# A change to a kernel

A Trainium2 kernel in raw Bass. Each change is traced through the code before it is run; then its result is given, and at the end why.

## The inputs

From the reference program:

~~~python
kernel_name = 'mk_adj_ffn_d1_adj_r2_4bbfc5'
~~~

The reference program's inputs, by name, type and shape:

~~~text
x: float32 [10000, 128]
adj: float32 [10000, 10000]
L0_gnn_item_feat: float32 [10000, 128]
L0_gnn_W_item: float32 [128, 128]
L0_gnn_b_item: float32 [128]
L0_gnn_W_user: float32 [128, 128]
L0_gnn_b_user: float32 [128]
L0_ffn_gate_w: float32 [128, 8]
L0_ffn_gate_b: float32 [8]
L0_ffn_w1: float32 [8, 128, 512]
L0_ffn_b1: float32 [8, 512]
L0_ffn_w2: float32 [8, 512, 128]
L0_ffn_b2: float32 [8, 128]
~~~

## The kernel

This version passes the check below. Parts that the changes do not touch are left out, as marked.

~~~python
from contextlib import ExitStack
import concourse.bass as bass
from concourse import mybir
ALU = mybir.AluOpType
ACT = mybir.ActivationFunctionType
AX = mybir.AxisListType
F32 = mybir.dt.float32
F32R = mybir.dt.float32r
U32 = mybir.dt.uint32
HID = 128
USERS = 10000
ITEMS = 10000
TILES = 4
TP = 125
BLOCK = TILES * TP
BLOCKS = USERS // BLOCK
FULL = ITEMS // 128
REM = ITEMS - FULL * 128
PACK = 3 * REM
CHUNKS = FULL + 1
# ... lines 21 to 32 left out
EXPERTS = 8
# ... lines 34 to 41 left out
RANK = [r for r, units in enumerate(RANK_UNITS) for _ in units]
UNIT_AT = [sum(t * p for t, p in units[:k]) for units in RANK_UNITS for k in range(len(units))]
UNIT_END = [at + t * p for at, (t, p) in zip(UNIT_AT, UNIT_SHAPE)]
# ... lines 45 to 49 left out
RUN = 14
RUNS = 120
SLOTS_E = RUNS * RUN
assert SLOTS_E >= max(UNIT_END)
SLOTS = EXPERTS * SLOTS_E
EDGE = EXPERTS * RUN
assert max(RUNS, EDGE) <= TP
# ... lines 57 to 60 left out
REC = 132
C_GATE, C_RSTD, C_NB, C_TOK = 128, 129, 130, 131
# ... lines 63 to 66 left out
ALL_LANDED = BLOCKS // 2 * TILES * 16
EPS = 1e-5
CLIP = 1.0e4
# ... lines 70 to 84 stand in the diff
            return ctx.enter_context(nc.sbuf_tensor(name, shape, dt))
        def sem(name):
            return ctx.enter_context(nc.semaphore(name))
        cst_at = -(-nc.sbuf_base // 32) * 32
        cst = sb("cst", [128, NCONST])
        w_user_lo = nc.alloc_sbuf_tensor_at("w_user_lo", [128, HID], F32R, offset=cst_at + 4 * COLS["w_user"][0])
        tri = nc.alloc_sbuf_tensor_at("tri", [TP, TP], F32R, offset=cst_at + 4 * COLS["tri"][0])
        w_user_hi = sb("w_user_hi", [128, HID], F32R)
        def const(name, rows=128):
            a, b = COLS[name]
# ... lines 95 to 100 stand in the diff
        h_raw = nc.alloc_sbuf_tensor_at("h_raw", [128, CHUNKS * HID], F32, offset=h_at)
        raw_at = nc.sbuf_base
        raw = sb("raw", [128, RAW, GMAX * BLOCK])
        a_lo = nc.alloc_sbuf_tensor_at("a_lo", [128, RAW, GMAX * BLOCK], F32R, offset=raw_at)
        a_hi = sb("a_hi", [128, HI_RING, GMAX * BLOCK], F32R)
        zeros = h_raw[:, 0:RUN * REC]
        xb = sb("xb", [TP, TILES, HID])
        xT = sb("xT", [128, BLOCK])
        rows_at = -(-nc.sbuf_base // 32) * 32
        rows = sb("rows", [TP, TILES, HID])
        xlT_lo = nc.alloc_sbuf_tensor_at("xlT_lo", [128, BLOCK], F32R, offset=rows_at)
# ... lines 112 to 118 stand in the diff
        items = late[:, 0:2 * GMAX * HID].rearrange("p (r n) -> p r n", r=2)
        one = sb("one", [TP, 2])
        one_r = sb("one_r", [TP, 2], F32R)
        ones = one_r[:, 0:1].broadcast_to([TP, TP])
        counts = sb("counts", [TP, EXPERTS], F32R)
# ... lines 124 to 135 left out
        lg = sb("lg", [TP, TILES, EXPERTS])
# ... lines 137 to 150 left out
        tok = sb("tok", [TP, 2, TILES])
# ... lines 152 to 154 left out
        used = sb("used", [RUNS, EXPERTS])
        clear_runs = sb("clear_runs", [RUNS, EXPERTS], U32)
        cut_of = sb("cut_of", [EDGE, EXPERTS])
        begun = h_raw[0:EDGE, RUN * REC:RUN * REC + RUNS]
        edge, runs_begun, edge_no, edge_slot, taken = (sb(name, [EDGE, 1]) for name in
                                                       ("edge", "runs_begun", "edge_no", "edge_slot", "taken"))
        clear_edge = sb("clear_edge", [EDGE, 1], U32)
# ... lines 162 to 182 left out
        def in_h_lo(at, n):
            return h_lo[:, at:at + 2 * n].rearrange("p (r n) -> p r n", r=2)
# ... lines 185 to 195 left out
        lead = used[0:1, :]
        landed_at = sb("landed_at", [1, BODY], U32)
# ... lines 198 to 204 stand in the diff
        ps_count = bank[7][0:TP, 0:EXPERTS]
        ps_total = bank[7][0:TP, EXPERTS:2 * EXPERTS]
        ps_h = [ps_h0, ps_h1]
# ... lines 208 to 213 stand in the diff
        first_half_hi = sem("first_half_hi")
        zeros_set = sem("zeros_set")
# ... lines 216 to 222 left out
        set_up = sem("set_up")
# ... lines 224 to 244 left out
        users_done = sem("users_done")
        xT_loaded = sem("xT_loaded")
        gate_mean_set = sem("gate_mean_set")
        gate_mean_done = sem("gate_mean_done")
# ... lines 249 to 254 stand in the diff
        rstd_ready = sem("rstd_ready")
        norm_ready = sem("norm_ready")
# ... lines 257 to 261 left out
        dve_chain = sem("dve_chain")
# ... lines 263 to 287 left out
        class Chain:
            def __init__(self, eng, s, per):
                self.eng, self.s, self.per, self.n, self.base = eng, s, per, 0, 0
# ... lines 291 to 301 stand in the diff
                for q in range(2):
                    body(i, q)
# ... lines 304 to 310 left out
                step(n)
        def has(at, lag, first=EARLY):
# ... lines 313 to 318 stand in the diff
            return UNIT_SHAPE[n][1]
        def unit_cols(n):
# ... lines 321 to 333 left out
        def wait_on_pool(pool, s, n, cell=0):
            pool.wait_ge(s, n)
            return nc.gpsimd.tensor_tensor(carrier_pool[:, cell:cell + 1], one[:, 0:1], one[:, 0:1], ALU.add)
        block = ctx.enter_context(nc.Block())
        @block.sync
        def _(sp):
            def load_items(g):
                if g >= 2:
                    sp.wait_ge(h_product, g - 1)
                a = FIRST[g] * 128
                b = min(a + SIZES[g] * 128, ITEMS)
                sp.dma_start(items[:, g % 2, 0:b - a], items_t[:, a:b]).then_inc(items_loaded[g % 2], 16)
            def body(i, q):
                b = i * 2 + q
                fixed = isinstance(b, int)
                for g in range(GROUPS):
                    if not fixed or b > 0 or g >= RAW:
                        sp.wait_ge(lo_used, b * GROUPS + g - RAW + 1)
# ... lines 352 to 354 left out
                    adj_b = adj_m[b] if fixed else adj_m[bass.ds(b, 1), :, :].rearrange("o p n -> (o p) n")
                    half = 2 * BLOCK if fixed and b == 0 and g == 0 else 0
                    if half:
                        sp.dma_start(raw[:, 0, 0:half], adj_b[:, 0:half],
                                     max_dma_last_dim=16384).then_inc(first_half_loaded, 16)
                    sp.dma_start(raw[:, g % RAW, half:n], adj_b[:, a + half:a + n],
# ... lines 361 to 366 stand in the diff
                    if fixed and b == 0 and 2 <= g + 1 < GROUPS:
                        load_items(g + 1)
                        if g == 1:
                            sp.dma_start(cst[:, :], consts).then_inc(consts_loaded, 16)
            def pack_h():
                sp.wait_ge(set_up, 4)
                sp.wait_ge(h_lo_ready, GROUPS)
                cols = slice(FULL * HID, CHUNKS * HID)
                sp.dma_start(h_hi[REM:2 * REM, cols].bitcast(F32), h_lo[0:REM, cols].bitcast(F32)).then_inc(h_packed, 16)
                sp.dma_start(h_hi[2 * REM:PACK, cols].bitcast(F32), h_hi[0:REM, cols].bitcast(F32)).then_inc(h_packed, 16)
            sp.dma_start(gnn[:, 0:2 * HID], item_consts).then_inc(item_consts_loaded, 16)
            load_items(0)
            load_items(1)
            blocks(sp, body)
            sp.wait_ge(order_ready, 1)
            expert = [sp.value_load(order[0:1, 0:1], min_val=0, max_val=EXPERTS - 1)]
            def landed(n):
                return sp.value_load(landed_at[0:1, n:n + 1], min_val=ALL_OF_17, max_val=ALL_LANDED)
            enough = {n: landed(n) for n in range(EARLY, UNITS_E)}
            def load_w1(r):
                w1_e = w1[bass.ds(expert[r], 1), :, :].rearrange("o p n -> (o p) n")
                if r >= 2:
                    sp.wait_ge(w1_lo_ready, r - 1)
                sp.dma_start(wb1[:, r % 2, :], w1_e).then_inc(w1_loaded[r % 2], 16)
            def load_w2(r):
                w2_e = w2[bass.ds(expert[r], 1), :, :].rearrange("o p n -> (o p) n")
                if r >= 2:
                    sp.wait_ge(yT_ready, RANK_AT[r - 1])
                sp.dma_start(wb2[:, r % 2, :], w2_e).then_inc(w2_loaded[r % 2], 16)
            def load_rec(n):
                at, t = expert[RANK[n]] * SLOTS_E + UNIT_AT[n], tiles(n)
                if n >= BODY:
                    sp.wait_ge(yout_ready, n - BODY + 1)
                if n < EARLY:
                    sp.wait_ge(scattered[0], ALL_OF_17)
                    sp.wait_ge(scattered[1], ALL_OF_17 - TILES * 16)
                elif n in enough:
                    for q in range(2):
                        sp.wait_ge(scattered[q], enough[n])
                elif n < BODY:
                    for q in range(2):
                        sp.wait_ge(scattered[q], ALL_LANDED)
# ... lines 409 to 411 left out
            def store_last_x1():
                sp.wait_ge(x1_ready, BLOCKS)
                sp.dma_start(out[(BLOCKS - 1) * BLOCK:USERS, :].rearrange("(p j) d -> p j d", j=TILES),
                             rec[:, 1, :, 0:HID]).then_inc(stored, 16)
            sp.wait_ge(lo_used, (BLOCKS - 1) * GROUPS + RAW + weight_slots)
            load_w1(0)
            load_w2(0)
            sp.wait_ge(lo_used, (BLOCKS - 1) * GROUPS + RAW + early_slots)
            for n in range(UNITS):
                r, k = RANK[n], n - RANK_AT[RANK[n]]
                if n == UNITS_E:
                    store_last_x1()
                    sp.wait_ge(order_ready, 2)
# ... lines 425 to 438 left out
            sp.wait_ge(passed_on[0], BLOCKS // 2 * TILES * 16)
            sp.wait_ge(passed_on[1], (BLOCKS // 2 - 1) * TILES * 16)
            sp.wait_ge(stored, 16)
            for u in range(YRING):
                sp.wait_ge(sent[u], sum(tiles(n) for n in range(u, UNITS, YRING)) * 16)
        @block.scalar
        def _(act):
# ... lines 446 to 452 left out
            def load_xT(b):
                act.dma_start(xT[:, :], x_t[bass.ds(b, 1), :, :].rearrange("o p n -> (o p) n")).then_inc(xT_loaded, 16)
            def h_high(g):
# ... lines 456 to 458 left out
                last = nc.scalar.copy(h_hi[:, a:a + m], h_raw[:, a:a + m])
                if m < n:
                    last = nc.scalar.copy(h_hi[0:REM, a + m:a + n], h_raw[0:REM, a + m:a + n])
                last.then_inc(h_hi_ready, 1)
            def high(b, g):
                half = 2 * BLOCK if isinstance(b, int) and b == 0 and g == 0 else 0
                if half:
                    act.wait_ge(first_half_loaded, 16)
                    nc.scalar.copy(a_hi[:, 0, 0:half], raw[:, 0, 0:half]).then_inc(first_half_hi, 1)
                act.wait_ge(raw_loaded[g % RAW], loads(b, g))
                if not isinstance(b, int) or b > 0 or g >= HI_RING:
                    act.wait_ge(hi_used, b * GROUPS + g - HI_RING + 1)
                    act.wait_ge(lo_ready, b * GROUPS + g - HI_RING + 1)
                if g == HI_RING - 1 and (not isinstance(b, int) or b > 0):
                    act.wait_ge(lo_used, b * GROUPS)
                m, n = full_cols(g), group_cols(g)
                last = nc.scalar.copy(a_hi[:, g % HI_RING, half:m], raw[:, g % RAW, half:m])
                if m < n:
                    last = nc.scalar.copy(a_hi[0:PACK, g % HI_RING, m:n], raw[0:PACK, g % RAW, m:n])
                last.then_inc(hi_ready, 1)
            def take_gnn(n, q):
                act.wait_ge(lo_used, (n + 1) * GROUPS)
                if not isinstance(n, int) or n > 0:
# ... lines 482 to 487 stand in the diff
                    act.wait_ge(scattered[q], pairs * (TILES * 16))
                    act.wait_ge(passed_on[q], pairs * (TILES * 16))
                for half, turned in enumerate(ps_turn_last if is_last(n) else ps_turn):
                    last = nc.scalar.copy(rec[:, q, 2 * half:2 * half + 2, 0:HID], turned[:, :, 0:HID])
                last.then_inc(x1_ready, 1)
            def normalize_x(b):
                act.wait_ge(x_norm, b + 1)
                if not isinstance(b, int) or b > 0:
                    act.wait_ge(users_done, b)
# ... lines 497 to 499 left out
                last.then_inc(xl_ready, 1)
            def take_xl(b):
# ... lines 502 to 508 stand in the diff
                nc.scalar.activation(ex[:, :, :], lgm[:, :, :], ACT.Exp).then_inc(exp_done, 1)
            def body(i, q):
                b = i * 2 + q
                fixed = isinstance(b, int)
                for g in range(GROUPS):
                    high(b, g)
                    if fixed and b == 0 and g + 1 < GROUPS:
                        h_high(g + 1)
                    if fixed and b == 0 and g == 3:
                        act.wait_ge(consts_loaded, 16)
# ... lines 519 to 524 stand in the diff
                        exps(b - 2)
                    if g == 8 and not is_last(b):
                        act.wait_ge(xl_ready, b + 1)
# ... lines 528 to 534 stand in the diff
                    if g == 11:
                        take_xl(b)
                    if g == 13:
                        if not fixed or b > 0:
                            act.wait_ge(x1T_ready, b)
                        load_xT(b)
            load_x(0, 0)
            act.wait_ge(set_up, 1)
            nc.scalar.copy(carrier_act[:, :], one[0:1, 0:1]).then_inc(act_begun, 1)
# ... lines 544 to 547 left out
            def split_w1(r):
# ... lines 549 to 551 left out
                nc.scalar.copy(w1_hi[:, r % 2, :], wb1[:, r % 2, :]).then_inc(w1_hi_ready, 1)
            def normalize_slots(n):
# ... lines 554 to 557 left out
                for j in range(tiles(n)):
                    last = nc.scalar.activation(x2q[0:p, n % 2, j, :], recq[0:p, u, j, 0:HID], ACT.Identity,
                                                scale=recq[0:p, u, j, C_RSTD:C_RSTD + 1],
                                                bias=recq[0:p, u, j, C_NB:C_NB + 1])
                last.then_inc(x2q_ready, 1)
            def slots_high(n):
# ... lines 564 to 567 left out
                nc.scalar.copy(x2q_hi[:, n % 2, 0:m], ps_in[:, 0:m]).then_inc(x2q_hi_ready, 1)
# ... lines 569 to 607 left out
            def step(at):
                if at < UNITS and RANK[at] >= 2 and at == RANK_AT[RANK[at]]:
                    split_w1(RANK[at])
                if has(at, LAG_IN, 5):
                    slots_high(at - LAG_IN)
                if has(at, 0, 6):
                    normalize_slots(at)
                if has(at, LAG_MID, 4):
                    take_mid(at - LAG_MID)
                if has(at, LAG_Y, 3):
                    take_y(at - LAG_Y)
            steps(act, step)
# ... lines 620 to 633 stand in the diff
                dve.wait_ge(item_consts_loaded, 16)
                dve.wait_ge(h_product, g + 1)
                n, a = SIZES[g], FIRST[g] * HID
                m = n - 1 if g == GROUPS - 1 else n
                last = v.tensor_tensor(h_raw[:, a:a + m * HID].rearrange("p (c d) -> p c d", d=HID),
                                       ps_h[g % 2][:, 0:m * HID].rearrange("p (c d) -> p c d", d=HID),
                                       b_item.unsqueeze(1).broadcast_to([128, m, HID]), ALU.add)
                if m < n:
                    last = v.tensor_tensor(h_raw[0:REM, a + m * HID:a + n * HID], ps_h[g % 2][0:REM, m * HID:n * HID],
                                           b_item[0:REM, :], ALU.add)
                last.then_inc(h_biased, 1)
            def low(b, g):
                dve.wait_ge(hi_ready, b * GROUPS + g + 1)
                m, n = full_cols(g), group_cols(g)
                last = v.tensor_tensor(a_lo[:, g % RAW, 0:m], raw[:, g % RAW, 0:m],
                                       a_hi[:, g % HI_RING, 0:m].bitcast(F32), ALU.subtract)
                if m < n:
                    last = v.tensor_tensor(a_hi[2 * REM:PACK, g % HI_RING, m:n], raw[2 * REM:PACK, g % RAW, m:n],
                                           a_hi[2 * REM:PACK, g % HI_RING, m:n].bitcast(F32), ALU.subtract)
                last.then_inc(lo_ready, 1)
            def variance(rows_of, stats, means, out_var, own_chain, done):
                for j in range(TILES):
                    last = v.bn_stats(stats[:, j, :], rows_of[:, j, 0:HID])
                own_chain.did(last)
# ... lines 658 to 660 left out
                own_chain.link(last)
                v.tensor_scalar(out_var[:, :].unsqueeze(2), means[:, :, 1:2], EPS, None,
                                ALU.add).then_inc(done, 1)
# ... lines 664 to 668 left out
            def x_offset(b):
                dve.wait_ge(x_rstd, b + 1)
                if not isinstance(b, int) or b > 0:
                    dve.wait_ge(xl_ready, b)
                v.scalar_tensor_tensor(out=xnb[:, :].unsqueeze(2), in0=xmv[:, :, 0:1], scalar=-1.0,
                                       in1=xrs[:, :].unsqueeze(2), op0=ALU.mult,
                                       op1=ALU.mult).then_inc(x_norm, 1)
            def xl_low(b):
                dve.wait_ge(xlT_ready, b + 1)
                v.tensor_tensor(xlT_lo[:, :], ps_x[:, 0:BLOCK], xlT_hi[:, :].bitcast(F32),
                                ALU.subtract).then_inc(xlT_lo_ready, 1)
            def clear_packed():
                dve.wait_ge(consts_loaded, 16)
                for lo, hi in ((32, 64), (64, 128)):
                    v.tensor_scalar(h_hi[lo:hi, FULL * HID:CHUNKS * HID], ident[lo:hi, :], 0.0, None,
                                    ALU.mult).then_inc(set_up, 1)
            def split_users():
                dve.wait_ge(w_user_hi_ready, 1)
                v.tensor_tensor(w_user_lo[:, :], const("w_user"), w_user_hi[:, :].bitcast(F32),
                                ALU.subtract).then_inc(w_user_lo_ready, 1)
# ... lines 689 to 695 stand in the diff
                v.memset(colsT[:, 0:HID], 1.0 / HID).then_inc(gate_mean_set, 1)
# ... lines 697 to 706 stand in the diff
                variance(rec[:, q, :, :], st, mv, ve, x1_chain, var_ready)
            def x1_offset(n, q):
                dve.wait_ge(rstd_ready, n + 1)
                v.scalar_tensor_tensor(out=rec[:, q, :, C_NB:C_NB + 1], in0=mv[:, :, 0:1], scalar=-1.0,
                                       in1=rec[:, q, :, C_RSTD:C_RSTD + 1], op0=ALU.mult,
                                       op1=ALU.mult).then_inc(norm_ready, 1)
            def choose(n, q):
                chain.round(n)
                dve.wait_ge(x1_ready, n + 1)
# ... lines 716 to 723 stand in the diff
                chain.link(v.tensor_reduce(mx[:, :], lg[:, :, :], AX.X, ALU.max))
                v.tensor_tensor(lgm[:, :, :], lg[:, :, :], each(mx), ALU.subtract).then_inc(shifted, 1)
            def pick(n):
                dve.wait_ge(shifted, n + 1)
                chain.link(v.scalar_tensor_tensor(out=wmask[:, :, :], in0=lgm[:, :, :], scalar=0.0, in1=rev,
                                                  op0=ALU.is_ge, op1=ALU.mult))
                chain.link(v.tensor_reduce(best[:, :], wmask[:, :, :], AX.X, ALU.max))
                chain.link(v.tensor_tensor(oh[:, :, :], rev, each(best), ALU.is_equal))
                chain.did(v.tensor_copy(run[:, 0, :], oh[:, 0, :]))
                chain.link(v.tensor_tensor(run[:, 1, :], oh[:, 0, :], oh[:, 1, :], ALU.add))
                chain.link(v.tensor_tensor(run[:, 2, :], run[:, 1, :].bitcast(F32), oh[:, 2, :], ALU.add))
                v.tensor_tensor(run[:, 3, :], run[:, 2, :].bitcast(F32), oh[:, 3, :], ALU.add).then_inc(run_ready, 1)
            def find_unused():
                dve.wait_ge(total_done, 1)
                unused_chain.round(0)
                unused_chain.link(v.tensor_scalar(cut[:, :], ps_total, float(CAP), None, ALU.min))
                unused_chain.did(v.tensor_scalar(used[:, :], cut[0:RUNS, :], const("run_at", RUNS), BEYOND,
                                                 ALU.is_gt, ALU.mult))
                unused_chain.link(v.tensor_tensor(cut_of[:, :], cut[0:EDGE, :], const("edge_of", EDGE), ALU.mult))
                unused_chain.link(v.tensor_reduce(edge[:, :], cut_of[:, :], AX.X, ALU.add))
# ... lines 744 to 751 stand in the diff
                unused_chain.link(v.tensor_scalar(edge_slot[:, :], runs_begun[:, :], float(RUN),
                                                  const("edge_at", EDGE), ALU.mult, ALU.add))
# ... lines 754 to 760 stand in the diff
                return t.unsqueeze(2).broadcast_to([1, EXPERTS, EXPERTS])
            def scratch_at(at):
                def scratch(n):
                    at[0] += n
                    return h_raw[0:1, at[0] - n:at[0]]
                return scratch
            def note_landed(link, kept, late_unit, n):
                link(v.tensor_scalar(late_unit, const("unit_end", 1), kept, None, ALU.is_gt))
                v.tensor_scalar(landed_at[:, n:n + UNITS_E], late_unit, float(TILES * 16),
                                float(ALL_OF_17), ALU.mult, ALU.add).then_inc(order_ready, 1)
            def find_first():
# ... lines 772 to 777 left out
                first_chain.link(v.scalar_tensor_tensor(out=key, in0=cut[0:1, :], scalar=float(2 * EXPERTS),
                                                        in1=number, op0=ALU.mult, op1=ALU.add))
                first_chain.link(v.tensor_tensor(more, by_place(key), by_expert(key), ALU.is_ge))
                first_chain.link(v.tensor_reduce(rank, more, AX.X, ALU.add))
                first_chain.link(v.tensor_scalar(leads, rank, float(EXPERTS), None, ALU.is_equal))
                first_chain.did(v.tensor_scalar(lead[:, :], leads, BEYOND, None, ALU.mult))
                first_chain.did(v.tensor_tensor(of_e, leads, number, ALU.mult))
                first_chain.link(v.tensor_tensor(of_n, leads, cut[0:1, :], ALU.mult))
                first_chain.did(v.tensor_reduce(placed_e, of_e, AX.X, ALU.add))
                first_chain.link(v.tensor_reduce(kept, of_n, AX.X, ALU.add))
                first_chain.did(v.tensor_scalar(order[:, 0:1], placed_e, -1.0, float(EXPERTS), ALU.mult, ALU.add))
                note_landed(first_chain.link, kept, scratch(UNITS_E), 0)
# ... lines 790 to 819 left out
            def settle(n, q):
# ... lines 821 to 834 left out
                v.scalar_tensor_tensor(out=slot[:, q, :], in0=drop[:, :], scalar=BEYOND,
                                       in1=slotf[:, :], op0=ALU.mult, op1=ALU.add).then_inc(slots_ready, 1)
            def body(i, q):
                b = i * 2 + q
                fixed = isinstance(b, int)
                for g in range(GROUPS):
# ... lines 841 to 857 left out
                    if is_last(b):
# ... lines 859 to 874 left out
                        assign(b - 2, q)
                    if g == 8 and (not fixed or b > 1):
# ... lines 877 to 883 stand in the diff
                    if g == 13 and (not fixed or 0 < b < BLOCKS - 1):
                        x1_offset(b - 1, 1 - q)
# ... lines 886 to 889 left out
                    if g == 19 and fixed and b == 0:
                        dve.wait_ge(h_product, GROUPS)
                        v.memset(rec[:, :, :, :], 0.0)
            v.memset(one[:, :], 1.0).then_inc(set_up, 1)
            v.memset(neghalf[:, :], -0.5).then_inc(set_up, 1)
            dve.wait_ge(set_up, 2)
# ... lines 896 to 899 left out
            def split_w1(r):
                dve.wait_ge(w1_hi_ready, r + 1)
                v.tensor_tensor(w1_lo[:, r % 2, :], wb1[:, r % 2, :], w1_hi[:, r % 2, :].bitcast(F32),
                                ALU.subtract).then_inc(w1_lo_ready, 1)
            def slots_low(n):
                dve.wait_ge(x2q_hi_ready, n + 1)
                m = unit_cols(n)
                v.tensor_tensor(x2q_lo[:, n % 2, 0:m], ps_in[:, 0:m], x2q_hi[:, n % 2, 0:m].bitcast(F32),
                                ALU.subtract).then_inc(x2q_lo_ready, 1)
            def gate_and_add(n):
# ... lines 910 to 917 left out
                v.tensor_tensor(yf.rearrange("p (j d) -> p j d", j=t),
                                ps_out[0:p, 0:d].rearrange("p (j d) -> p j d", j=t),
                                recq[0:p, r, 0:t, C_GATE:C_GATE + 1].broadcast_to([p, t, HID]),
                                ALU.mult).then_inc(y_gated, 1)
# ... lines 922 to 924 left out
                v.tensor_scalar(mask, yf, 0.0, 0.0, ALU.mult, ALU.not_equal).then_inc(y_parts, 1)
                dve.wait_ge(y_parts, n * 3 + 1)
                v.tensor_tensor(pos, pos, neg, ALU.add).then_inc(y_parts, 1)
# ... lines 928 to 934 left out
                v.tensor_tensor(yout[0:p, u, 0:t, :], yf.rearrange("p (j d) -> p j d", j=t), recq[0:p, r, 0:t, 0:HID],
                                ALU.add).then_inc(yout_ready, 1)
# ... lines 937 to 963 left out
        def _(pool):
# ... lines 965 to 979 left out
            def x1_scale(n, q):
                pool.wait_ge(var_ready, n + 1)
                p.tensor_tensor(rec[:, q, :, C_RSTD:C_RSTD + 1], ve[:, :].unsqueeze(2),
                                neghalf[:, :].unsqueeze(2), ALU.pow).then_inc(rstd_ready, 1)
# ... lines 984 to 1036 left out
            pool.wait_ge(set_up, 2)
# ... lines 1038 to 1055 left out
        def _(pe):
# ... lines 1057 to 1066 left out
            def high_part(b, q, g):
                fixed = isinstance(b, int)
# ... lines 1069 to 1087 left out
            def low_part(b, q, g):
# ... lines 1089 to 1094 left out
                if g == GROUPS - 1:
                    if isinstance(b, int) and b == 0:
                        pe.wait_ge(h_packed, 32)
                    c = FULL - FIRST[g]
                    last = nc.tensor.matmul(acc[q][:, 0:BLOCK], h_hi[:, FULL * HID:CHUNKS * HID],
                                            a_hi[:, g % HI_RING, c * BLOCK:(c + 1) * BLOCK],
                                            start=False, stop=True)
                last.then_inc(lo_used, 1)
            def turn_x(b):
                pe.wait_ge(consts_loaded, 16)
                pe.wait_ge(xl_ready, b + 1)
                if not isinstance(b, int) or b > 0:
                    pe.wait_ge(xlT_lo_ready, b)
                for j in range(TILES):
                    last = nc.tensor.transpose(ps_x[:, j * TP:(j + 1) * TP], rows[:, j, :], ident[0:TP, 0:TP])
                last.then_inc(xl_turned, 1)
            def users(b, q):
                pe.wait_ge(w_user_lo_ready, 1)
                pe.wait_ge(xlT_lo_ready, b + 1)
                nc.tensor.matmul(acc[q][:, 0:BLOCK], w_user_hi[:, :], xlT_hi[:, :], start=False, stop=False)
                nc.tensor.matmul(acc[q][:, 0:BLOCK], w_user_lo[:, :], xlT_hi[:, :], start=False, stop=False)
# ... lines 1116 to 1130 stand in the diff
                nc.tensor.matmul(ps_count, tri[:, :], run[:, 3, :], start=True, stop=False)
                nc.tensor.matmul(ps_count, ones, counts[:, :], start=False, stop=True).then_inc(count_done, 1)
            def total(m):
                pe.wait_ge(run_ready, m + 1)
                nc.tensor.matmul(ps_total, ones, run[:, 3, :], start=True, stop=False)
                nc.tensor.matmul(ps_total, ones, counts[:, :], start=False, stop=True).then_inc(total_done, 1)
            def gate_mean():
                pe.wait_ge(set_up, 8)
                pe.wait_ge(gate_mean_set, 1)
                nc.tensor.matmul(ps_x[:, 0:EXPERTS], colsT[:, 0:HID], const("gate_w"), start=True,
                                 stop=True).then_inc(gate_mean_done, 1)
            def body(i, q):
                b = i * 2 + q
                fixed = isinstance(b, int)
                for g in range(GROUPS):
# ... lines 1146 to 1152 left out
                    elif not fixed or b > 0:
                        low_part(b - 1, 1 - q, GROUPS - 1)
                    if g == 4 and (not fixed or b > 1):
# ... lines 1156 to 1162 stand in the diff
                    if g == 14:
                        users(b, q)
                    if is_last(b):
# ... lines 1166 to 1169 left out
            def turn_slots(n):
# ... lines 1171 to 1174 left out
                for j in range(tiles(n)):
                    last = nc.tensor.transpose(ps_in[:, j * p:(j + 1) * p], x2q[0:p, n % 2, j, :], ident[0:p, 0:p])
                last.then_inc(x2q_turned, 1)
            def mid(n, chunks=range(FC)):
# ... lines 1179 to 1181 left out
                for f in chunks:
                    if n > 0:
                        pe.wait_ge(hm_ready, (n - 1) * FC + f + 1)
                    cols = slice(f * 128, (f + 1) * 128)
                    to = ps_mid[f][:, 0:m]
                    nc.tensor.matmul(to, w1_hi[:, w, cols], x2q_hi[:, n % 2, 0:m], start=True, stop=False)
                    nc.tensor.matmul(to, w1_lo[:, w, cols], x2q_hi[:, n % 2, 0:m], start=False, stop=False)
                    nc.tensor.matmul(to, w1_hi[:, w, cols], x2q_lo[:, n % 2, 0:m], start=False,
# ... lines 1190 to 1209 left out
            pe.wait_ge(set_up, 1)
# ... lines 1211 to 1238 left out
            def step(at):
                if has(at, LAG_IN, 5):
                    turn_slots(at - LAG_IN)
                if has(at, LAG_MID, 4):
                    mid(at - LAG_MID)
                if has(at, LAG_OUT, 3):
                    turn_y(at - LAG_OUT)
                if has(at, LAG_Y, 4):
                    second(at - LAG_Y)
            steps(pe, step)
def kernel(x, adj, L0_gnn_item_feat, L0_gnn_W_item, L0_gnn_b_item, L0_gnn_W_user, L0_gnn_b_user,
           L0_ffn_gate_w, L0_ffn_gate_b, L0_ffn_w1, L0_ffn_b1, L0_ffn_w2, L0_ffn_b2):
    import numpy as np
    import concourse.bacc as bacc
    from concourse.bass_utils import run_bass_kernel_spmd
    adj_t = np.asarray(adj).reshape(BLOCKS, TP, TILES, ITEMS).transpose(0, 3, 2, 1)
    adj_m = np.ascontiguousarray(
        adj_t[:, :FULL * 128].reshape(BLOCKS, FULL, 128, TILES, TP).transpose(0, 2, 1, 3, 4)
    ).reshape(BLOCKS, 128, FULL * BLOCK)
    adj_r = np.tile(adj_t[:, FULL * 128:].reshape(BLOCKS, REM, BLOCK), (1, 3, 1))
    consts = np.zeros((128, NCONST), np.float32)
    def put(name, a):
        lo, hi = COLS[name]
        consts[:a.shape[0], lo:hi] = a
# ... lines 1263 to 1280 stand in the diff
    put("b_user", np.asarray(L0_gnn_b_user).reshape(HID, 1))
    arrays = {
        "adj_m": adj_m,
        "adj_r": adj_r,
        "items_t": np.ascontiguousarray(np.asarray(L0_gnn_item_feat).T),
        "x": np.ascontiguousarray(np.asarray(x)),
# ... lines 1287 to 1292 stand in the diff
        "w2": np.concatenate([
            np.asarray(L0_ffn_w2).reshape(EXPERTS, FC, 128, HID).transpose(0, 2, 1, 3).reshape(EXPERTS, 128, FC * HID),
            np.asarray(L0_ffn_b1).reshape(EXPERTS, FC, 128).transpose(0, 2, 1),
            np.asarray(L0_ffn_b2).reshape(EXPERTS, HID, 1)], axis=2),
# ... lines 1297 to 1300 left out
    rec_d = nc.dram_tensor("records", (SLOTS, REC), F32, kind="Internal").ap()
    out = nc.dram_tensor("out", (USERS, HID), F32, kind="ExternalOutput").ap()
    build(nc, *aps, rec_d, out)
    r = run_bass_kernel_spmd(nc, [arrays], core_ids=[0])
    return r.results[0]["out"]
~~~

## The check

Each version is built for the chip and then run in the instruction-level simulator with its race detector on. The run must end, and the outputs must be finite and agree with the reference within bounds. A version can fail by a data race, a semaphore race, a deadlock, NaN or inf, wrong values, a read of memory that it has not written, or a refusal by the build. The simulator fills memory that was never written with NaN and refuses most reads of bytes that still belong to an earlier tile.

## Change 1, to the kernel above

~~~diff
--- before.py
+++ after.py
@@ -70,15 +70,15 @@
 W2 = FC * HID + FC + 1
 COLS = {}
 _at = 0
-for _name, _n in (("ident", HID), ("gate_w", EXPERTS), ("w_user", HID), ("tri", TP), ("rev", TILES * EXPERTS), ("tok", 2 * TILES),
-                  ("gate_b", TILES * EXPERTS),
+for _name, _n in (("ident", HID), ("gate_w", EXPERTS), ("w_user", HID), ("tri", TP),
+                  ("rev", EXPERTS), ("tok", 2 * TILES), ("gate_b", EXPERTS),
                   ("run_at", 1), ("run_no", EXPERTS), ("edge_of", EXPERTS),
-                  ("starts", RUNS), ("edge_no", 1), ("edge_at", 1), ("b_user", 1),
+                  ("edge_no", 1), ("edge_at", 1), ("b_user", 1),
                   ("unit_end", UNITS_E)):
     COLS[_name] = (_at, _at + _n)
     _at += _n
 NCONST = _at
-def build(nc, adj_m, adj_r, items_t, x, x_t, consts, item_consts, w1, w2, rec_d, out):
+def build(nc, adj_m, adj_r, items_t, x, x_t, consts, run_starts, item_consts, w1, w2, rec_d, out):
     ctx = ExitStack()
     with ctx:
         def sb(name, shape, dt=F32):
@@ -95,6 +95,12 @@
             return cst[0:rows, a:b]
         ident = const("ident")
         turn_w = cst[:, COLS["ident"][0]:COLS["gate_w"][1]]
+        turn_at = -(-nc.sbuf_base // 32) * 32
+        turn_r = sb("turn_r", [128, HID + 2 * EXPERTS], F32R)
+        starts = nc.alloc_sbuf_tensor_at("starts", [EDGE, RUNS], F32, offset=turn_at)
+        ident_r, gate_hi, gate_lo = (turn_r[:, a:b] for a, b in
+                                     ((0, HID), (HID, HID + EXPERTS), (HID + EXPERTS, HID + 2 * EXPERTS)))
+        turn_hi, turn_lo = turn_r[:, :], turn_r[:, 0:HID + EXPERTS]
         h_hi = sb("h_hi", [128, CHUNKS * HID], F32R)
         h_at = nc.sbuf_base
         h_lo = sb("h_lo", [128, CHUNKS * HID], F32R)
@@ -112,7 +118,10 @@
         cols_at = -(-nc.sbuf_base // 32) * 32
         colsT = sb("colsT", [128, BLOCK])
         xlT_hi = nc.alloc_sbuf_tensor_at("xlT_hi", [128, BLOCK], F32R, offset=cols_at)
+        gnn_at = -(-nc.sbuf_base // 32) * 32
         gnn = sb("gnn", [128, BLOCK])
+        x1T_lo = nc.alloc_sbuf_tensor_at("x1T_lo", [128, BLOCK], F32R, offset=gnn_at)
+        x1T_hi = xlT_hi
         w_item, b_item = gnn[:, 0:HID], gnn[:, HID:2 * HID]
         late = sb("late", [128, 2 * TILES * REC])
         rec = late[0:TP, :].rearrange("p (q j c) -> p q j c", q=2, j=TILES)
@@ -198,7 +207,7 @@
         bank = [ctx.enter_context(nc.psum_tensor(f"bank{i}", [128, 512], F32)) for i in range(8)]
         acc = bank[0:2]
         _, ps_x, _, ps_h0, ps_h1 = bank[2:7]
-        TURN = HID + EXPERTS
+        TURN = HID + 2 * EXPERTS
         ps_turn, ps_turn_last = ([t[0:TP, a:a + 2 * TURN].rearrange("p (j c) -> p j c", j=2) for t, a in pair]
                                  for pair in (((bank[2], 0), (bank[4], 0)),
                                               ((bank[6], 0), (bank[7], 2 * EXPERTS))))
@@ -208,6 +217,7 @@
         ps_mid = [bank[0], bank[2], bank[3], bank[1]]
         ps_in, ps_y, ps_out = bank[4], bank[5], bank[6]
         consts_loaded = sem("consts_loaded")
+        starts_loaded = sem("starts_loaded")
         item_consts_loaded = sem("item_consts_loaded")
         act_begun = sem("act_begun")
         first_half_loaded = sem("first_half_loaded")
@@ -249,6 +259,8 @@
         gate_centred = sem("gate_centred")
         gnn_ready = sem("gnn_ready")
         x1T_ready = sem("x1T_ready")
+        x1T_hi_ready = sem("x1T_hi_ready")
+        x1T_lo_ready = sem("x1T_lo_ready")
         x1_turned = sem("x1_turned")
         x1_ready = sem("x1_ready")
         var_ready = sem("var_ready")
@@ -291,11 +303,11 @@
             def round(self, r):
                 assert self.n in (0, self.per), (self.n, self.per)
                 self.n, self.base = 0, r * self.per
-            def did(self, ins):
-                ins.then_inc(self.s, 1)
-                self.n += 1
-            def link(self, ins):
-                self.did(ins)
+            def did(self, ins, by=1):
+                ins.then_inc(self.s, by)
+                self.n += by
+            def link(self, ins, by=1):
+                self.did(ins, by)
                 self.eng.wait_ge(self.s, self.base + self.n)
         def blocks(eng, body):
             for i in range(PEEL // 2):
@@ -313,6 +325,8 @@
             return first <= at - lag < UNITS
         def is_last(b, of=1):
             return isinstance(b, int) and b >= BLOCKS - of
+        def is_split(n):
+            return not is_last(n, 2)
         def tiles(n):
             return UNIT_SHAPE[n][0]
         def slot_rows(n):
@@ -361,6 +375,9 @@
                                  max_dma_last_dim=16384).then_inc(raw_loaded[g % RAW], 16)
                     if fixed and b == 1 and g == 2:
                         pack_h()
+                    if is_last(b) and g == 0:
+                        sp.wait_ge(x1_turned, BLOCKS - 2)
+                        sp.dma_start(starts[:, :], run_starts).then_inc(starts_loaded, 16)
                     if last:
                         rem_b = adj_r[b] if fixed else adj_r[bass.ds(b, 1), :, :].rearrange("o p n -> (o p) n")
                         sp.dma_start(raw[0:PACK, g % RAW, n:n + BLOCK], rem_b).then_inc(raw_loaded[g % RAW], 16)
@@ -482,6 +499,12 @@
                     act.wait_ge(x1_turned, n)
                 nc.scalar.activation(gnn[:, 0:BLOCK], acc[q][:, 0:BLOCK], ACT.Relu,
                                      bias=const("b_user")).then_inc(gnn_ready, 1)
+            def x1_high(n):
+                act.wait_ge(x1T_ready, n + 1)
+                act.wait_ge(users_done, n + 1)
+                if isinstance(n, int) and n == 0:
+                    act.wait_ge(gate_mean_done, 1)
+                nc.scalar.copy(x1T_hi[:, :], gnn[:, :]).then_inc(x1T_hi_ready, 1)
             def take_x1(n, q, pairs):
                 act.wait_ge(x1_turned, n + 1)
                 if not isinstance(n, int) or n > 1:
@@ -502,7 +525,7 @@
                 act.wait_ge(xl_turned, b + 1)
                 if not isinstance(b, int) or b > 0:
                     act.wait_ge(users_done, b)
-                    act.wait_ge(gate_mean_done, 1)
+                    act.wait_ge(x1_turned, b)
                 nc.scalar.copy(xlT_hi[:, :], ps_x[:, 0:BLOCK]).then_inc(xlT_ready, 1)
             def exps(m):
                 act.wait_ge(shifted, m + 1)
@@ -519,6 +542,8 @@
                         nc.scalar.copy(w_user_hi[:, :], const("w_user")).then_inc(w_user_hi_ready, 1)
                     if g == 4 and (not fixed or b > 0):
                         take_gnn(b - 1, 1 - q)
+                    if g == 6 and (not fixed or 0 < b < BLOCKS - 1):
+                        x1_high(b - 1)
                     if g == 6:
                         normalize_x(b)
                     if g == 7 and (not fixed or b > 1):
@@ -528,7 +553,7 @@
                         load_x(i + q, 1 - q)
                     if g == 6 and is_last(b):
                         take_x1(b - 1, 0, i + q - 1)
-                    if g == 10 and (not fixed or 0 < b < BLOCKS - 1):
+                    if g == 11 and (not fixed or 0 < b < BLOCKS - 1):
                         take_x1(b - 1, 1 - q, i + q - 1)
                     if g == 11 and is_last(b):
                         exps(b - 1)
@@ -620,14 +645,13 @@
         @block.vector
         def _(dve):
             v = nc.vector
-            chain = Chain(dve, dve_chain, 23)
+            chain = Chain(dve, dve_chain, 24)
             x_chain = Chain(dve, x_chain_done, 2)
             x1_chain = Chain(dve, x1_chain_done, 2)
             unused_chain = Chain(dve, dve_unused_chain, 9)
             first_chain = Chain(dve, dve_first_chain, 11)
             rest_chain = Chain(dve, dve_rest_chain, 12)
-            rev = const("rev", TP).rearrange("p (j e) -> p j e", j=TILES)
-            gate_b = const("gate_b", TP).rearrange("p (j e) -> p j e", j=TILES)
+            rev, gate_b = (const(name, TP).unsqueeze(1).broadcast_to([TP, TILES, EXPERTS]) for name in ("rev", "gate_b"))
             def each(t):
                 return t[:, :].unsqueeze(2).broadcast_to([TP, TILES, EXPERTS])
             def h_bias(g):
@@ -689,7 +713,7 @@
             def set_up_consts():
                 dve.wait_ge(users_done, 1)
                 v.tensor_copy(tok[:, :, :].rearrange("p a j -> p (a j)"), const("tok", TP)).then_inc(set_up, 1)
-                v.tensor_scalar(counts[:, :], const("gate_b", TP)[:, 0:EXPERTS], 0.0, None, ALU.mult).then_inc(set_up, 1)
+                v.tensor_scalar(counts[:, :], const("gate_b", TP), 0.0, None, ALU.mult).then_inc(set_up, 1)
                 v.tensor_copy(tri[:, :], const("tri", TP)).then_inc(set_up, 1)
                 dve.wait_ge(set_up, 1)
                 v.tensor_copy(one_r[:, :], one[:, :]).then_inc(set_up, 1)
@@ -697,10 +721,19 @@
             def centre_gate():
                 dve.wait_ge(gate_mean_done, 1)
                 v.tensor_tensor(const("gate_w"), const("gate_w"), ps_x[:, 0:EXPERTS], ALU.subtract).then_inc(gate_centred, 1)
+                v.tensor_copy(ident_r, ident).then_inc(gate_centred, 1)
+                dve.wait_ge(gate_centred, 1)
+                v.tensor_copy(gate_hi, const("gate_w")).then_inc(gate_centred, 1)
+                dve.wait_ge(gate_centred, 3)
+                v.tensor_tensor(gate_lo, const("gate_w"), gate_hi.bitcast(F32), ALU.subtract).then_inc(gate_centred, 1)
             def add_x(n):
                 dve.wait_ge(gnn_ready, n + 1)
                 dve.wait_ge(xT_loaded, (n + 1) * 16)
                 v.tensor_tensor(gnn[:, :], gnn[:, :], xT[:, :], ALU.add).then_inc(x1T_ready, 1)
+            def x1_low(n):
+                dve.wait_ge(x1T_hi_ready, n + 1)
+                v.tensor_tensor(x1T_lo[:, :], gnn[:, :], x1T_hi[:, :].bitcast(F32),
+                                ALU.subtract).then_inc(x1T_lo_ready, 1)
             def x1_variance(n, q):
                 x1_chain.round(n)
                 dve.wait_ge(x1_ready, n + 1)
@@ -716,8 +749,17 @@
                 dve.wait_ge(rstd_ready, n + 1)
                 for half, turned in enumerate(ps_turn_last if is_last(n) else ps_turn):
                     pair = slice(2 * half, 2 * half + 2)
-                    chain.link(v.tensor_tensor(lg[:, pair, :], turned[:, :, HID:TURN],
-                                               rec[:, q, pair, C_RSTD:C_RSTD + 1].broadcast_to([TP, 2, EXPERTS]),
+                    if is_split(n):
+                        chain.link(v.tensor_reduce(lg[:, pair, :],
+                                                   turned[:, :, HID:TURN].rearrange("p j (s e) -> p j e s", s=2),
+                                                   AX.X, ALU.add))
+                    else:
+                        chain.link(v.tensor_tensor(lg[:, pair, :], turned[:, :, HID:HID + EXPERTS],
+                                                   rec[:, q, pair, C_RSTD:C_RSTD + 1].broadcast_to([TP, 2, EXPERTS]),
+                                                   ALU.mult), by=1 + half)
+                if is_split(n):
+                    chain.link(v.tensor_tensor(lg[:, :, :], lg[:, :, :],
+                                               rec[:, q, :, C_RSTD:C_RSTD + 1].broadcast_to([TP, TILES, EXPERTS]),
                                                ALU.mult))
                 chain.link(v.tensor_tensor(lg[:, :, :], lg[:, :, :], gate_b, ALU.add))
                 chain.did(v.tensor_scalar(tok[:, :, :], tok[:, :, :], float(BLOCK), None, ALU.add))
@@ -744,8 +786,9 @@
                 v.tensor_tensor(clear_runs[:, :], used[:, :], const("run_no", RUNS),
                                 ALU.add).then_inc(clear_runs_ready, 1)
             def find_edges():
+                dve.wait_ge(starts_loaded, 16)
                 dve.wait_ge(hi_used, (BLOCKS - 1) * GROUPS + 4)
-                unused_chain.link(v.tensor_scalar(begun[:, :], const("starts", EDGE), edge[:, :], None, ALU.is_lt))
+                unused_chain.link(v.tensor_scalar(begun[:, :], starts[:, :], edge[:, :], None, ALU.is_lt))
                 unused_chain.link(v.tensor_reduce(runs_begun[:, :], begun[:, :], AX.X, ALU.add))
                 unused_chain.did(v.tensor_scalar(edge_no[:, :], runs_begun[:, :], float(RUN), const("edge_no", EDGE),
                                                  ALU.mult, ALU.add))
@@ -754,7 +797,7 @@
                 unused_chain.link(v.tensor_tensor(taken[:, :], edge[:, :], edge_no[:, :], ALU.is_gt))
                 v.scalar_tensor_tensor(out=clear_edge[:, :], in0=taken[:, :], scalar=BEYOND,
                                        in1=edge_slot[:, :], op0=ALU.mult, op1=ALU.add).then_inc(clear_edge_ready, 1)
-            number = rev[0:1, 0, :]
+            number = const("rev", 1)
             def by_expert(t):
                 return t.unsqueeze(1).broadcast_to([1, EXPERTS, EXPERTS])
             def by_place(t):
@@ -877,7 +920,9 @@
                         settle(b - 2, q)
                     if g == 5 and (not fixed or 0 < b < BLOCKS - 1):
                         add_x(b - 1)
-                    if g == 10 and (not fixed or 0 < b < BLOCKS - 1):
+                    if g == 6 and (not fixed or 0 < b < BLOCKS - 1):
+                        x1_low(b - 1)
+                    if g == 11 and (not fixed or 0 < b < BLOCKS - 1):
                         x1_variance(b - 1, 1 - q)
                     if g == 12 and fixed and b == BLOCKS - 2:
                         find_unused()
@@ -1116,15 +1161,23 @@
                 nc.tensor.matmul(acc[q][:, 0:BLOCK], w_user_hi[:, :], xlT_lo[:, :], start=False,
                                  stop=False).then_inc(users_done, 1)
             def turn_x1(n):
-                pe.wait_ge(gate_centred, 1)
-                pe.wait_ge(x1T_ready, n + 1)
+                pe.wait_ge(gate_centred, 4)
+                if is_split(n):
+                    pe.wait_ge(x1T_lo_ready, n + 1)
+                else:
+                    pe.wait_ge(x1T_ready, n + 1)
                 if not isinstance(n, int) or n > 0:
                     pe.wait_ge(x1_ready, n)
                     pe.wait_ge(shifted, n)
                 turned = ps_turn_last if is_last(n) else ps_turn
                 for j in range(TILES):
-                    last = nc.tensor.matmul(turned[j // 2][:, j % 2, :], gnn[:, j * TP:(j + 1) * TP], turn_w[:, :],
-                                            start=True, stop=True)
+                    to, cols = turned[j // 2][:, j % 2, :], slice(j * TP, (j + 1) * TP)
+                    if is_split(n):
+                        nc.tensor.matmul(to, x1T_hi[:, cols], turn_hi, start=True, stop=False)
+                        last = nc.tensor.matmul(to[:, 0:HID + EXPERTS], x1T_lo[:, cols], turn_lo,
+                                                start=False, stop=True)
+                    else:
+                        last = nc.tensor.matmul(to[:, 0:HID + EXPERTS], gnn[:, cols], turn_w, start=True, stop=True)
                 last.then_inc(x1_turned, 1)
             def count(m):
                 pe.wait_ge(run_ready, m + 1)
@@ -1156,7 +1209,7 @@
                         if fixed and b == BLOCKS - 2:
                             total(b - 2)
                         count(b - 2)
-                    if g == (3 if is_last(b) else 5) and (not fixed or b > 0):
+                    if g == (3 if is_last(b) else 6) and (not fixed or b > 0):
                         turn_x1(b - 1)
                     if g == 8:
                         turn_x(b)
@@ -1263,18 +1316,17 @@
     q = np.arange(TP)
     put("ident", np.eye(128, dtype=np.float32))
     put("tri", (q[:, None] < q[None, :]).astype(np.float32))
-    put("rev", np.tile((EXPERTS - np.arange(EXPERTS)).astype(np.float32), (TP, TILES)))
+    put("rev", np.tile((EXPERTS - np.arange(EXPERTS)).astype(np.float32), (TP, 1)))
     tok = q[:, None] * TILES + np.arange(TILES)[None, :] - BLOCK
     put("tok", np.concatenate([tok, tok + BEYOND], axis=1).astype(np.float32))
     put("w_user", np.asarray(L0_gnn_W_user).T)
     put("gate_w", np.asarray(L0_ffn_gate_w))
-    put("gate_b", np.tile(np.asarray(L0_ffn_gate_b), (TP, TILES)))
+    put("gate_b", np.tile(np.asarray(L0_ffn_gate_b), (TP, 1)))
     e = np.arange(EXPERTS)
     put("run_at", (np.arange(RUNS) * RUN).astype(np.float32)[:, None])
     put("run_no", (e[None, :] * (SLOTS_E // RUN) + np.arange(RUNS)[:, None]).astype(np.float32))
     r = np.arange(EDGE)
     put("edge_of", (r[:, None] // RUN == e[None, :]).astype(np.float32))
-    put("starts", np.tile((np.arange(RUNS) * RUN).astype(np.float32), (EDGE, 1)))
     put("edge_no", (r % RUN - RUN).astype(np.float32)[:, None])
     put("edge_at", (r // RUN * SLOTS_E + r % RUN - RUN).astype(np.float32)[:, None])
     put("unit_end", np.minimum(UNIT_END[:UNITS_E], CAP)[None, :].astype(np.float32))
@@ -1287,6 +1339,7 @@
         "x_t": np.ascontiguousarray(np.asarray(x).reshape(BLOCKS, TP, TILES, HID).transpose(0, 3, 2, 1)
                                     ).reshape(BLOCKS, HID, BLOCK),
         "consts": consts,
+        "run_starts": np.tile((np.arange(RUNS) * RUN).astype(np.float32), (EDGE, 1)),
         "item_consts": np.concatenate([np.asarray(L0_gnn_W_item).T, np.tile(np.asarray(L0_gnn_b_item), (128, 1))],
                                       axis=1),
         "w1": np.ascontiguousarray(np.asarray(L0_ffn_w1)),
~~~

### Trace

1. The hunks, in order.
   - `COLS`: `rev` and `gate_b` go from 32 to 8 columns; `starts` (120) leaves; `build` takes `run_starts`.
   - New `turn_r` [128,144] F32R, with alias `starts` [112,120].
   - `x1T_lo` aliases `gnn`; `x1T_hi` is `xlT_hi`.
   - `TURN` goes from 136 to 144 (banks 2, 4, 6, 7).
   - New semaphores `starts_loaded`, `x1T_hi_ready`, `x1T_lo_ready`; `Chain` gets `by`.
   - `is_split`; SP loads `starts` in the last block.
   - ACT gets `x1_high`; `take_xl` waits `x1_turned`, no longer `gate_mean_done`; `take_x1` moves to g 11.
   - DVE: chain of 24, broadcast `rev`/`gate_b`, longer `centre_gate`, `x1_low`, new `choose`, `find_edges` waits, `x1_variance` at g 11.
   - PE: `turn_x1` splits and moves to g 6. Host arrays follow.

2. Constants and space. The columns lost are 24 + 24 + 120 = 168, or 672 bytes per partition; `turn_r` adds 576. Space does not grow. `ident` and `gate_w` stay adjacent, so `turn_w` is still 136 columns. `const("rev", TP).unsqueeze(1).broadcast_to(...)` gives [125,4,8], and `number = const("rev", 1)` is [1,8] as before. `put` writes (125,8) into 8 columns. `"run_starts"` sits between `"consts"` and `"item_consts"` in the dict, as in the signature; the lines forming `aps` are left out.

3. PSUM extents. Two slots take 288 fp32. `ps_turn_last` in bank 7 starts at 16 and ends at 304, under 512, clear of `ps_count` (0:8) and `ps_total` (8:16). For j=0 the first matmul writes 0:144 with `start=True`, the second adds to 0:136; then j=1 opens with `start=True`. That clears the bank's written-bits, but group j=0 is finished, and the Trainium skill's PSUM page says only bits are cleared, not data. The second group opens only after the first one's last matmul, and matmuls run in program order.

4. Does the arithmetic hold? The hi pass gives [x_hi, x_hi·g_hi, x_hi·g_lo]; the lo pass adds [x_lo, x_lo·g_hi]. `tensor_reduce` over `"p j (s e) -> p j e s"` adds columns 128+e and 136+e. Only x_lo·g_lo is dropped. The later multiply by rstd covers all tiles. The values agree to rounding.

5. `gate_centred`. DVE increments: subtract 1, `ident_r` 2, `gate_hi` 3, `gate_lo` 4. `wait_ge(gate_centred, 1)` comes after two increments were issued: can the wrong one meet it? Both come from the DVE's in-order queue, so the first increment is the subtract's. `gate_lo` waits for 3, so `gate_hi` has landed. PE waits 4.

6. Chain count. Split: reduce, reduce, multiply = 3. Not split: `by=1 + half` gives 1 + 2 = 3. Before it was 2, so 23 becomes 24 on either path, and every `round(n)` base agrees. An increment of 2 from a vector instruction is unusual: the skill's overview lists compute increments as 1. The value itself is used consistently, with no two producers; whether a builder objects is not shown.

7. `xlT_hi` as `x1T_hi`. Block b=1: `x1_high(0)` waits `x1T_ready` 1, `users_done` 1 and `gate_mean_done` 1. `users(0)` had waited `xlT_lo_ready` 1, so `xl_low(0)`'s read is covered too; the memset of `colsT` and its matmul are covered by `gate_mean_done`. Then `take_xl(1)` at g 11 waits `x1_turned` 1, which follows `gate_centred` 4 and `x1T_lo_ready` 1, so both readers of `x1T_hi` are done. Middle b=10: `users_done` 10, then `x1_turned` 10. Last b=19: `x1_turned` 19 comes from `turn_x1(18)` at PE g 3. The dropped `gate_mean_done` is implied by `x1_turned`.

8. `gnn` as `x1T_lo`. `x1_low` overwrites exactly its own input after `x1T_hi_ready`, so ACT's read is over; add_x's write reaches it through `x1T_ready`, then ACT. `take_gnn(n)` waits `x1_turned` n, so PE's read of lo for n-1 is over. For n=18 the unsplit path reads `gnn` after `x1T_ready` 19, and `take_gnn(18)` rewrote it after `x1_turned` 18.

9. Split boundaries. `x1_high` and `x1_low` run for b=1..18, n=0..17. `is_split` is false for 18 and 19. A loop variable counts as split, and b=19 is an int, so n=18 is too. Counts 1..18 match `x1T_lo_ready, n + 1`.

10. Can the g 6 placement lock up? PE at g 6 waits for DVE `x1_low`, which waits for ACT `x1_high`, which needs `add_x` (DVE g 5) and `users_done` b from the previous block. Neither needs PE's later work. ACT reaches g 6 through `high(b, 6)`, which needs earlier PE groups only. `take_x1` at g 11 precedes `take_xl` in ACT's order, and DVE `x1_variance` moved to the same g. In block 1, `x1_high(0)` needs `gate_mean_set`, a DVE memset whose call site is left out. The old PE g 5 `turn_x1` already needed its result, which limits how late it can be but does not settle it exactly.

11. `ps_x` and the turn banks. `turn_x(1)` (g 8) follows `turn_x1(0)` (g 6), which waits `gate_centred` 4, so DVE's read of the mean is finished. `turn_x1(n)` still waits `x1_ready` n and `shifted` n, so ACT's copy and DVE's new reduce have left banks 2 and 4; `choose` waits `x1_ready` n+1, so DVE and ACT do not meet in a bank.

12. `starts` over `turn_r`. 480 bytes fit in 576. SP waits `x1_turned` 18, i.e. `turn_x1(17)`, the last reader of `turn_r`; its writes precede that by `gate_centred`. `find_edges` waits `starts_loaded` 16 from the only DMA on it. SP's wait is for block 18's g 6, whose loads were already issued, so no cycle.

13. Forecast. No fault follows from the printed lines. The riskiest new access is ACT's write of `x1T_hi` over `xlT_hi`, closed by `act.wait_ge(users_done, n + 1)` one way and `act.wait_ge(x1_turned, b)` the other. Left open are the increment by 2 and the unseen call site of the gate memset. A pass is expected.

Verdict before the run: it passes the check (chance of passing: 83 in 100).

### Result

The version passed the check. It also gave the right result on a Trainium2 chip.

## Why change 1 passed

A near version read memory that it had not written, or went out of bounds:

~~~text
RuntimeError: Attempt to read data for sbuf tensor cst (id: 6) accessed memory that's potentially conflicting with
  - turn_r_51 (line 98, 
~~~

From that version to this one (the hunks that bear on the fault; 10 others are left out):

~~~diff
--- before.py
+++ after.py
@@ -71,13 +71,13 @@
 COLS = {}
 _at = 0
-for _name, _n in (("gate_w", EXPERTS), ("ident", HID), ("gate_hi", EXPERTS), ("gate_lo", EXPERTS), ("w_user", HID), ("tri", TP),
+for _name, _n in (("ident", HID), ("gate_w", EXPERTS), ("w_user", HID), ("tri", TP),
                   ("rev", EXPERTS), ("tok", 2 * TILES), ("gate_b", EXPERTS),
                   ("run_at", 1), ("run_no", EXPERTS), ("edge_of", EXPERTS),
-                  ("starts", RUNS), ("edge_no", 1), ("edge_at", 1), ("b_user", 1),
+                  ("edge_no", 1), ("edge_at", 1), ("b_user", 1),
                   ("unit_end", UNITS_E)):
     COLS[_name] = (_at, _at + _n)
     _at += _n
 NCONST = _at
-def build(nc, adj_m, adj_r, items_t, x, x_t, consts, item_consts, w1, w2, rec_d, out):
+def build(nc, adj_m, adj_r, items_t, x, x_t, consts, run_starts, item_consts, w1, w2, rec_d, out):
     ctx = ExitStack()
     with ctx:
@@ -95,8 +95,11 @@
             return cst[0:rows, a:b]
         ident = const("ident")
-        turn_w = cst[:, COLS["gate_w"][0]:COLS["ident"][1]]
-        turn_r = nc.alloc_sbuf_tensor_at("turn_r", [128, HID + 2 * EXPERTS], F32R, offset=cst_at + 4 * COLS["ident"][0])
+        turn_w = cst[:, COLS["ident"][0]:COLS["gate_w"][1]]
+        turn_at = -(-nc.sbuf_base // 32) * 32
+        turn_r = sb("turn_r", [128, HID + 2 * EXPERTS], F32R)
+        starts = nc.alloc_sbuf_tensor_at("starts", [EDGE, RUNS], F32, offset=turn_at)
         ident_r, gate_hi, gate_lo = (turn_r[:, a:b] for a, b in
                                      ((0, HID), (HID, HID + EXPERTS), (HID + EXPERTS, HID + 2 * EXPERTS)))
+        turn_hi, turn_lo = turn_r[:, :], turn_r[:, 0:HID + EXPERTS]
         h_hi = sb("h_hi", [128, CHUNKS * HID], F32R)
         h_at = nc.sbuf_base
@@ -699,6 +704,4 @@
             def clear_packed():
                 dve.wait_ge(consts_loaded, 16)
-                v.tensor_copy(ident_r, ident).then_inc(ident_ready, 1)
-                dve.wait_ge(ident_ready, 1)
                 for lo, hi in ((32, 64), (64, 128)):
                     v.tensor_scalar(h_hi[lo:hi, FULL * HID:CHUNKS * HID], ident[lo:hi, :], 0.0, None,
@@ -719,7 +722,8 @@
                 dve.wait_ge(gate_mean_done, 1)
                 v.tensor_tensor(const("gate_w"), const("gate_w"), ps_x[:, 0:EXPERTS], ALU.subtract).then_inc(gate_centred, 1)
+                v.tensor_copy(ident_r, ident).then_inc(gate_centred, 1)
                 dve.wait_ge(gate_centred, 1)
                 v.tensor_copy(gate_hi, const("gate_w")).then_inc(gate_centred, 1)
-                dve.wait_ge(gate_centred, 2)
+                dve.wait_ge(gate_centred, 3)
                 v.tensor_tensor(gate_lo, const("gate_w"), gate_hi.bitcast(F32), ALU.subtract).then_inc(gate_centred, 1)
             def add_x(n):
@@ -1142,5 +1147,5 @@
                 last.then_inc(lo_used, 1)
             def turn_x(b):
-                pe.wait_ge(ident_ready, 1)
+                pe.wait_ge(consts_loaded, 16)
                 pe.wait_ge(xl_ready, b + 1)
                 if not isinstance(b, int) or b > 0:
~~~

The weakest place is where the rounded identity lives. `ident` is read under the name `cst` throughout, for example `ident[lo:hi, :]` in `clear_packed`, `ident[0:TP, 0:TP]` in `turn_x`, `ident[0:p, 0:p]` in `turn_slots`, and `turn_w` for the last two blocks. The line that keeps those bytes its own is `turn_r = sb("turn_r", [128, HID + 2 * EXPERTS], F32R)`.

The near version placed `turn_r` at `offset=cst_at + 4 * COLS["ident"][0]`. Its `v.tensor_copy(ident_r, ident)` gave those bytes to `turn_r`, and a later read through `cst` was refused. The message names `cst` and `turn_r` but not the reader; it is likely `ident[lo:hi, :]`, the next use on the same queue. The rule is the check's and the message's: most reads under the old name of bytes last written under another tensor's name are refused. `w_user_lo` and `tri` also lie over `cst`, but no printed line reads those columns under `cst` after the aliasing write.

The hunks printed above add one overlay that the near version did not have, `starts` on `turn_r`. `sp.wait_ge(x1_turned, BLOCKS - 2)` holds its load until `turn_x1(17)`, the last user of `turn_r`, is done, and `find_edges` reads it under the name `starts`.

The trace in hindsight. The forecast was right. Recounted: 168 columns or 672 bytes leave `cst`, `turn_r` takes 576, two slots take 288 fp32, `choose` counts 3 before the `gate_b` add on both paths, 480 bytes of `starts` fit. Steps 7, 8 and 12 decided it by ordering both overlays in `gnn`/`xlT_hi` and `starts` over `turn_r`. The trace did not ask where `ident_r` lies relative to `cst`, which is where the near version broke; step 2 only counted its bytes. Steps 2 and 10 leaned on left-out lines (`aps`, the call site of the gate memset), and step 9 on the peeling of the last blocks. The result settles these and the increment by 2 in step 6.

To carry over. When a rounded copy of a constant is added, check whether its storage overlays the original, and list every later read under the original name. An overlay passes this check only when no such read of the kind that the check refuses follows the copy, unless those bytes are first written again under the original name, as `take_gnn` does for `gnn`.
